# A change to a kernel

A Trainium2 kernel in raw Bass. Each change is traced through the code before it is run; then its result is given, and at the end why.

## The inputs

From the reference program:

~~~python
kernel_name = 'mk_gnn_ffn_d1_gnn_r8_e8e657'
~~~

The reference program's inputs, by name, type and shape:

~~~text
x: float32 [1250, 768]
src: int32 [40000]
dst: int32 [40000]
L0_gnn_W1: float32 [768, 1024]
L0_gnn_a_src1: float32 [4, 256]
L0_gnn_a_dst1: float32 [4, 256]
L0_gnn_b1: float32 [1024]
L0_gnn_g1: float32 [1024]
L0_gnn_be1: float32 [1024]
L0_gnn_Wr1: float32 [768, 1024]
L0_gnn_br1: float32 [1024]
L0_gnn_W2: float32 [1024, 768]
L0_gnn_a_src2: float32 [1, 768]
L0_gnn_a_dst2: float32 [1, 768]
L0_gnn_b2: float32 [768]
L0_gnn_g2: float32 [768]
L0_gnn_be2: float32 [768]
L0_gnn_Wr2: float32 [1024, 768]
L0_gnn_br2: float32 [768]
L0_ffn_Wqk: float32 [768, 1536]
L0_ffn_bqk: float32 [1536]
L0_ffn_Wv: float32 [3, 768, 256]
L0_ffn_bv: float32 [3, 256]
L0_ffn_conv_w: float32 [256, 1, 3]
L0_ffn_conv_b: float32 [256]
L0_ffn_glob: float32 [4, 256]
L0_ffn_pos_bias: float32 [64, 64]
L0_ffn_Wg1: float32 [768, 32]
L0_ffn_bg1: float32 [32]
L0_ffn_Wg2: float32 [32, 3]
L0_ffn_bg2: float32 [3]
L0_ffn_Wp: float32 [768, 768]
L0_ffn_bp: float32 [768]
~~~

## The kernel

This version passes the check below. Parts that the changes do not touch are left out, as marked.

~~~python
import concourse.bass as bass
from concourse import mybir
from contextlib import ExitStack
FP32 = mybir.dt.float32
FP32R = mybir.dt.float32r
FP16 = mybir.dt.float16
BF16 = mybir.dt.bfloat16
I32 = mybir.dt.int32
U16 = mybir.dt.uint16
ALU = mybir.AluOpType
ACT = mybir.ActivationFunctionType
AX = mybir.AxisListType
NODES, C_IN = 1250, 768
P = 128
NB = 10
NPAD = NB * P
KT = C_IN // P
HEADS, HID = 4, 256
HC = HEADS * HID
HKT = HC // P
EDGES, EDGE_P = 40000, 125
CHUNKS = EDGES // EDGE_P
GROUP = 4
# ... lines 24 to 28 left out
ABSENT = -1.0e30
BANK = 512
class Chain:
    def __init__(self, eng, sem, links=0, turn=0):
        self.eng, self.sem, self.links, self.turn, self.n = eng, sem, links, turn, 0
    def __call__(self, instruction):
        instruction.then_inc(self.sem, 1)
        self.n += 1
        self.eng.wait_ge(self.sem, self.turn * self.links + self.n)
    def end(self):
        assert self.n == self.links, self.n
# ... lines 40 to 45 left out
                def _(pool):
                    nc.clear_and_free_semaphores(sems)
    ctx.callback(clear)
    def sb(name, shape, dt):
        return ctx.enter_context(nc.sbuf_tensor(name, shape, dt))
    def ps(name, shape, dt=FP32):
        return ctx.enter_context(nc.psum_tensor(name, shape, dt))
    def sem(name):
        sems.append(nc.alloc_semaphore(name))
        return sems[-1]
    return sb, ps, sem
def blocks_by_two(eng):
    with eng.Fori(0, NB // 2) as turn:
        for u in (0, 1):
            yield turn * 2 + u, u, turn
def x_loads(b, u):
    return (b - u) * 8 + 16
def one_ahead(eng, early, late, done=0, peel=False):
# ... lines 64 to 77 left out
class PartedWeight:
    def __init__(self, sem, name, w, buffers, parts, kt):
        self.tiles = w.rearrange("(k p) n -> k p n", p=P)
# ... lines 81 to 116 stand in the diff
        table = sb("table", [1, 3, NB], I32)
        shifted = sb("shifted", [P, NPAD + (NB - 1) * P], BF16)
# ... lines 119 to 124 stand in the diff
        sums = [ps(f"sums{u}", [P, 3 * BANK]) for u in (0, 1)]
        stored = [sem(f"stored{u}") for u in (0, 1)]
# ... lines 127 to 132 stand in the diff
            return [eng.value_load(table[0:1, i, bass.ds(b, 1)], min_val=0, max_val=m)
                    for i, m in enumerate((GROUPS - 1, GROUPS, GROUPS * (NB - 1)))]
        def first_chunk(eng, first, i):
            return nc.s_assert_within(
                eng.snap((first + i) * GROUP), 0, CHUNKS - GROUP,
                skip_runtime_bounds_check_because="the table's ends lie within the groups")
# ... lines 139 to 155 left out
        def _(pool):
            pool.iota(upward[:, :], pattern=[[1, GROUPS], [0, GROUP]], base=1, channel_multiplier=0,
                      allow_small_or_imprecise_dtypes=True).then_inc(consts, 1)
            pool.iota(downward[:, :], pattern=[[-1, GROUPS], [0, GROUP]], base=GROUPS,
# ... lines 160 to 165 stand in the diff
                               compare_op=ALU.not_equal, fill=1.0, base=0, pattern=[[-1, P]],
                               channel_multiplier=1).then_inc(ids_ready, 1)
            pool.wait_ge(span_ready, 1)
            pool.partition_all_reduce(span_all[0:EDGE_P, :], span[0:EDGE_P, :], EDGE_P,
                                      bass.bass_isa.ReduceOp.max).then_inc(span_reduced, 1)
            for weight in parted:
                weight.low(pool)
        @block.vector
        def _(dve):
# ... lines 175 to 181 stand in the diff
            for b in range(NB):
                link(dve.tensor_scalar(member[:, :], block_f[:, :], float(b), None, ALU.is_equal))
# ... lines 184 to 189 left out
            end, start, groups, total = (row[0:1, i, :] for i in range(4))
# ... lines 191 to 202 left out
            dve.wait_ge(ids_ready, 1)
            with dve.Fori(0, NB) as b:
                first, groups, before = bounds(dve, b)
                with dve.Fori(0, groups) as i:
                    turn = before + i
                    slot = dve.snap((turn % 2) * GROUP)
# ... lines 209 to 217 stand in the diff
                    last.then_inc(hot_ready, 1)
        @block.tensor
        def _(pe):
            pe.sem_inc(slots_free, 2)
            pe.wait_ge(ids_ready, 3)
            pe.wait_ge(table_ready, 1)
            for b, u, _ in blocks_by_two(pe):
                first, groups, before = bounds(pe, b)
# ... lines 226 to 230 left out
                              skip_group_check=True)
                with pe.Fori(0, groups) as i:
# ... lines 233 to 238 stand in the diff
                            last = pe.matmul(sums[u][:, n:n + w], dst_hot[0:EDGE_P, bass.ds(slot + j, 1), :],
                                             src_hot[0:EDGE_P, bass.ds(slot + j, 1), n:n + w],
                                             start=False, stop=True, skip_group_check=True)
                    last.then_inc(slots_free, 1)
        @block.scalar
        def _(act):
            act.sem_inc(sums_free, 2)
# ... lines 246 to 256 stand in the diff
    stats_ready, root_ready, passed, count = pool_sems
    parts = width // 2 if width // 2 <= BANK else BANK
# ... lines 259 to 261 left out
    split_wait(dve, passed)
    dve.bn_aggr(stats[:, 0:2], stats[:, 8:8 + 6 * n]).then_inc(stats_ready, 1)
    dve.wait_ge(root_ready, count)
    return dve.tensor_scalar(out, value, stats[:, 0:1], stats[:, 3:4], ALU.subtract, ALU.mult)
def root(nc, pool, stats, eps_half, chain):
    chain(pool.tensor_tensor(stats[:, 2:3], stats[:, 1:2], eps_half[:, 0:1], ALU.add))
    return pool.tensor_tensor(stats[:, 3:4], stats[:, 2:3], eps_half[:, 1:2], ALU.pow)
def split_products(a, b):
# ... lines 270 to 291 stand in the diff
    PARTS = [(n, min(BANK, F - n)) for n in range(0, F, BANK)]
    with ExitStack() as ctx:
        sb, ps, sem = scope(nc, ctx)
        L = f"_p{heads}"
        skip_bias = sb("skip_bias" + L, [P, F], FP32)
        att = sb("att" + L, [P, 2, F], FP32)
        xt = [sb(f"xt{L}{u}", [P, C], FP32) for u in (0, 1)]
        xT = [[sb(f"xT{part}{L}{u}", [P, kt, P], FP32R) for part in (0, 1)] for u in (0, 1)]
        stats = [sb(f"stats{L}{u}", [P, 24], FP32) for u in (0, 1)]
# ... lines 301 to 304 left out
        parted = PartedWeight(sem, "late" + L, late_skips, [t[:, :] for t in out], skips, kt) if late_skips is not None else None
        ps_t = ps("ps_t" + L, [P, 2 * BANK])
# ... lines 307 to 316 left out
        x_in, res_in, skip_out = ([sem(f"{n}{L}{u}") for u in (0, 1)] for n in ("x_in", "res_in", "skip_out"))
        block = ctx.enter_context(nc.Block())
# ... lines 319 to 321 left out
        def _(sp):
            for b, u, _ in blocks_by_two(sp):
                sp.wait_ge(x_free, b + 1)
                sp.dma_start(xt[u][:, :], rows_of(x, b)).then_inc(x_in[u], 16)
        @block.gpsimd
        def _(pool):
# ... lines 328 to 333 left out
            if normalized:
                for b, u, _ in blocks_by_two(pool):
                    chain = Chain(pool, pool_order, 1, b)
# ... lines 337 to 339 left out
            if residual is not None:
                for b, u, _ in blocks_by_two(pool):
                    pool.wait_ge(skip_out[u], x_loads(b, u))
                    pool.dma_start(out[u][:, :], rows_of(residual, b)).then_inc(res_in[u], 16)
                    pool.wait_ge(res_in[u], x_loads(b, u))
                    pool.tensor_tensor(out[u][:, :], out[u][:, :], skip_bias[:, :], ALU.add).then_inc(biased, 1)
        @block.vector
        def _(dve):
# ... lines 348 to 361 stand in the diff
                                  xT[u][0][:, :, :], ALU.subtract).then_inc(xT_moved, 1)
            def finish(b, u):
# ... lines 364 to 376 left out
                if len(xl) == 2:
                    dve.wait_ge(low_kept, b + 1)
                    dve.tensor_tensor(xl[1][:, bass.ds(b, 1), :], ps_w[:, 0:F].unsqueeze(1),
                                      xl[0][:, bass.ds(b, 1), :], ALU.subtract).then_inc(product_free, 1)
                dve.wait_ge(skipped, b + 1)
                if residual is None:
                    dve.wait_ge(skip_out[u], x_loads(b, u))
                    dve.tensor_tensor(out[u][:, :], ps_s[:, 0:F], skip_bias[:, :], ALU.add).then_inc(skip_free, 1)
# ... lines 385 to 396 stand in the diff
            act.sem_inc(product_free, 1)
            act.sem_inc(skip_free, 1)
            act.sem_inc(row_free, 1)
            def move_xT(b, u):
                act.wait_ge(turned, b + 3)
                act.activation(xT[u][0][:, :, :], ps_t[:, 0:C].rearrange("p (k c) -> p k c", k=kt), ACT.Copy).then_inc(high_moved, 1)
# ... lines 403 to 420 left out
        def _(pe):
            pe.sem_inc(turned, 2)
            def transposes(b, u):
                if normalized:
                    pe.wait_ge(xn_ready, b + 1)
                else:
                    pe.wait_ge(x_in[u], x_loads(b, u))
                pe.wait_ge(xT_moved, b + 1)
                for k in range(kt):
                    last = pe.transpose(ps_t[:, k * P:(k + 1) * P], xt[u][:, k * P:(k + 1) * P], ident[:, :])
                last.then_inc(turned, 1)
                pe.wait_ge(turned, b + 3)
                pe.sem_inc(x_free, 1)
            def products(b, u):
                pe.wait_ge(xT_moved, b + 2)
                for to, of, free, done in ((ps_w, weights, product_free, product), (ps_s, skips, skip_free, skipped)):
# ... lines 437 to 445 left out
                    last.then_inc(done, 1)
# ... lines 447 to 449 left out
                          start=True, stop=True).then_inc(row_ready, 1)
# ... lines 451 to 457 stand in the diff
    PER_UNIT = -(-width // BANK)
    PER_BANK = max(1, BANK // width)
    SPLIT = len(xl) == 2
    def staged(eng, steps):
        longest = max(lag for lag, _ in steps)
        def tick(turn, j, first=-longest, end=UNITS):
# ... lines 464 to 468 left out
        for turn in range(peeled):
# ... lines 470 to 482 left out
    with ExitStack() as ctx:
        sb, ps, sem = scope(nc, ctx)
        L = f"_{heads}"
        rows = sb("rows" + L, [P, 3, F], FP32)
        bias_row, gain_row, shift_row = (rows[:, i, :] for i in range(3))
        edge_t = [sb(f"edge_t{L}{u}", [P, NPAD], U16) for u in (0, 1)]
        absent = [sb(f"absent{L}{u}", [P, NPAD], FP32) for u in range(min(2, heads))]
        present = [sb(f"present{L}{u}", [P, NPAD], FP32) for u in (0, 1)]
        steep = [sb(f"steep{L}{u}", [P, NPAD], FP32) for u in (0, 1)]
        flat = [sb(f"flat{L}{u}", [P, NPAD], FP32) for u in (0, 1)]
        weight = [sb(f"weight{L}{u}", [P, NPAD], FP32) for u in (0, 1)]
        weight_T = [[sb(f"weight_T{part}{L}{u}", [P, NB, P], FP32R if SPLIT else FP32)
# ... lines 495 to 499 left out
        stats = [sb(f"stats{L}{u}", [P, 24], FP32) for u in (0, 1)]
        ps_t = [ps(f"ps_t{L}{u}", [P, 3 * BANK]) for u in (0, 1)]
        ps_o = ps("ps_o" + L, [P, 2 * BANK])
        (rows_in, absent_ready, present_ready, order_max, max_ready, steep_ready, flat_ready, larger_ready,
         weight_ready, order_total, inverse_ready, turned, high_ready, T_ready, summed, sums_free, biased,
         order_stats, passed, stats_ready, pool_order, root_ready, scaled_out, gained, shifted_out, h_free,
         h_ready) = (
            sem(n + L) for n in (
# ... lines 508 to 510 left out
                "stats_ready", "pool_order", "root_ready", "scaled_out", "gained", "shifted_out", "h_free",
                "h_ready"))
# ... lines 513 to 523 stand in the diff
                sp.wait_ge(h_free, b + 1)
# ... lines 525 to 536 stand in the diff
        def _(pool):
            pool.wait_ge(rows_in, 48)
            def finish(b, u, then_bias):
                chain = Chain(pool, pool_order, 3, b)
                pool.wait_ge(stats_ready, b + 1)
# ... lines 542 to 554 left out
            with pool.Fori(0, NB // 2 - 1) as turn:
# ... lines 556 to 568 stand in the diff
                u, bu, c = j % 2, j // heads % 2, cols[j % 2]
                no_edge = absent[bu % len(absent)]
                if head == 0:
                    dve.wait_ge(edges_in[bu], x_loads(b, bu))
                    dve.tensor_scalar(no_edge[:, :], edge_t[bu][:, :], 0.0, ABSENT, ALU.is_equal, ALU.mult).then_inc(absent_ready, 1)
                    dve.wait_ge(absent_ready, b + 1)
                    split_wait(dve, passed)
                dve.wait_ge(flat_ready, unit + 1)
                split_wait(dve, passed)
                dve.tensor_tensor_reduce(out=present[u][:, :], in0=src_row[:, head, :], in1=no_edge[:, :],
                                         scale=1.0, scalar=2 * ABSENT, op0=ALU.add, op1=ALU.max,
                                         accum_out=c[:, 0:1]).then_inc(present_ready, 1)
            def biases(b, head, unit, j):
                c = cols[j % 2]
                dve.wait_ge(present_ready, unit + 1)
                link = Chain(dve, order_max, 2, unit)
# ... lines 585 to 613 left out
            def low_part(b, head, unit, j):
                u = j % 2
                dve.wait_ge(high_ready, unit + 1)
                dve.tensor_tensor(weight_T[u][1][:, :, :], ps_t[u][:, 0:NPAD].rearrange("p (s d) -> p s d", d=P),
                                  weight_T[u][0][:, :, :], ALU.subtract).then_inc(T_ready, 1)
# ... lines 619 to 651 left out
        def _(act):
# ... lines 653 to 657 left out
            def exponentials(b, head, unit, j):
                u = j % 2
                act.wait_ge(max_ready, unit + 1)
# ... lines 661 to 666 stand in the diff
                act.wait_ge(turned, unit + 3)
                act.activation(weight_T[u][0][:, :, :], ps_t[u][:, 0:NPAD].rearrange("p (s d) -> p s d", d=P),
                               ACT.Copy).then_inc(high_ready if SPLIT else T_ready, 1)
            def take(b, head, unit, j):
                bu = j // heads % 2
# ... lines 672 to 684 left out
            def store(b, head, unit, j):
                if head != heads - 1:
                    return
                bu = j // heads % 2
                act.wait_ge(h_ready, b + 1)
                act.dma_start(rows_of(out, b), h[bu][:, :]).then_inc(h_out[bu], 16)
            def scale(b, head, unit, j):
                if head != heads - 1:
                    return
                bu = j // heads % 2
                act.wait_ge(root_ready, b + 1)
                act.activation(h[bu][:, :], h[bu][:, :], ACT.Identity, scale=stats[bu][:, 3:4],
                               bias=stats[bu][:, 5:6]).then_inc(scaled_out, 1)
# ... lines 698 to 704 stand in the diff
        def _(pe):
            pe.sem_inc(turned, 2)
            pe.sem_inc(summed, 2 * PER_UNIT)
            def turn_weights(b, head, unit, j):
                u = j % 2
                pe.wait_ge(weight_ready, unit + 3)
# ... lines 711 to 730 left out
class ThirdsOfWeights:
    def __init__(self, sem, name, buffers, parts):
        self.buffers, self.parts = buffers, parts
        self.loaded = [sem(f"{name}_loaded{u}") for u in (0, 1)]
        self.high_done, self.split = sem(name + "_high_done"), sem(name + "_split")
    def start(self, sp):
        sp.sem_inc(self.split, 2)
    def load(self, sp, turn, sources, first=0):
        for g in range(first, first + len(sources)):
            sp.wait_ge(self.split, turn * 3 + (2, 1, 3)[g])
            sp.dma_start(self.buffers[g % 2], sources[g - first]).then_inc(self.loaded[g % 2], 16)
    def high(self, act, turn, g):
        act.wait_ge(self.loaded[g % 2], 16 * (turn + 1 if g == 1 else turn * 2 + 1 + g // 2))
        act.activation(self.parts[0][:, g, :, :], self.buffers[g % 2], ACT.Copy).then_inc(self.high_done, 1)
    def low(self, pool, turn):
        for g in range(3):
            pool.wait_ge(self.high_done, turn * 3 + g + 1)
            pool.tensor_tensor(self.parts[1][:, g, :, :], self.buffers[g % 2], self.parts[0][:, g, :, :],
                               ALU.subtract).then_inc(self.split, 1)
    def wait(self, eng, turn):
        eng.wait_ge(self.split, turn * 3 + 5)
def expert_weights(wqk, wv, e):
    qk = wqk.rearrange("(k p) (g e c) -> g p k e c", p=P, g=2, e=EXPERTS)
# ... lines 754 to 764 stand in the diff
        gate_w2 = sb("gate_w2", [GATE, EXPERTS], FP32)
        gate_b2 = sb("gate_b2", [P, 1, EXPERTS], FP32)
        hidden = sb("gate_hidden", [GATE, NPAD], FP32)
# ... lines 768 to 787 stand in the diff
            pool.wait_ge(cleared, 1)
            pool.dma_start(gate_w1[:, :, 0:GATE], w1.rearrange("(k p) n -> p k n", p=P)).then_inc(gates_in, 16)
# ... lines 790 to 862 stand in the diff
                                 gate_w2[:, :], start=True, stop=True)
            last.then_inc(logits_done, 1)
        @block.scalar
        def _(act):
            act.sem_inc(moved, 2)
            thirds.start(act)
# ... lines 869 to 878 stand in the diff
            act.activation(hidden[:, :], ps_h[0:GATE, 0:NPAD], ACT.Relu, bias=gate_b1[:, :]).then_inc(hidden_ready, 1)
            thirds.load(act, 0, expert_weights(wqk, wv, 0)[2:3], first=2)
            thirds.high(act, 0, 2)
# ... lines 882 to 906 left out
def run_experts(nc, xnT, wqk, bqk, wv, bv, conv_w, conv_b, w_out, w, buffers, gate, share, ident, y):
    CT = HD // P
# ... lines 909 to 912 left out
        sb, ps, sem = scope(nc, ctx)
# ... lines 914 to 917 left out
        raw = sb("raw_q", [P, CT, NODES + 2], FP32)
# ... lines 919 to 937 left out
        block = ctx.enter_context(nc.Block())
        @block.sync
        def _(sp):
            sp.dma_start(qk_bias[:, :, :, :], bqk.rearrange("(g e c p) -> p g e c", g=2, e=EXPERTS, c=CT, p=P),
                         allow_slow_non_contiguous=True).then_inc(loaded, 16)
            sp.dma_start(v_bias[:, :, :].rearrange("p e c -> p (e c)"), bv.rearrange("e c -> (e c)").partition_broadcast(P)).then_inc(loaded, 16)
            sp.dma_start(taps[:, 0, :, :], conv_w.rearrange("(c p) o t -> p c (o t)", p=P)).then_inc(loaded, 16)
            sp.dma_start(tap_bias[:, 0, :], conv_b.rearrange("(c p) -> p c", p=P),
                         allow_slow_non_contiguous=True).then_inc(loaded, 16)
            thirds.start(sp)
            with sp.Fori(0, EXPERTS - 1) as e:
                thirds.load(sp, e, expert_weights(wqk, wv, e + 1))
            thirds.load(sp, EXPERTS - 1, [w_out.rearrange("(k p) (g c) -> g p k c", p=P, g=3)[g] for g in range(3)])
# ... lines 951 to 1114 left out
        sb, ps, sem = scope(nc, ctx)
# ... lines 1116 to 1118 left out
        xt = [sb(f"xt_o{u}", [P, C_IN], FP32) for u in (0, 1)]
        out_t = [sb(f"out_t{u}", [P, C_IN], FP32) for u in (0, 1)]
        ps_t, ps_o = ps("ps_t_o", [P, 2 * BANK]), [ps(f"ps_o_o{u}", [P, 2 * BANK]) for u in (0, 1)]
        loaded, y_ready, turned, high_moved, moved, product, taken, out_ready = (
            sem(n + "_o") for n in ("loaded", "y_ready", "turned", "high_moved", "moved", "product", "taken",
                                    "out_ready"))
        x_in, stored = ([sem(f"{n}_o{u}") for u in (0, 1)] for n in ("x_in", "stored"))
        block = ctx.enter_context(nc.Block())
# ... lines 1127 to 1129 left out
        def _(sp):
            sp.dma_start(bias_row[:, :], bias.partition_broadcast(P)).then_inc(loaded, 16)
            for u in (0, 1):
                sp.sem_inc(stored[u], 16)
            for b, u, _ in blocks_by_two(sp):
                sp.wait_ge(out_ready, b + 1)
                sp.dma_start(xt[u][:, :], rows_of(x, b)).then_inc(x_in[u], 16)
        @block.gpsimd
        def _(pool):
            for b, u, _ in blocks_by_two(pool):
                pool.wait_ge(turned, b + 1)
                pool.tensor_copy(yt[u][:, :], y[:, bass.ds(b, 1), :].rearrange("p b c -> p (b c)")).then_inc(y_ready, 1)
# ... lines 1142 to 1144 left out
            def transposes(b, u):
                pe.wait_ge(y_ready, b + 1)
                pe.wait_ge(moved, b + 1)
                for k in range(KT):
                    last = pe.transpose(ps_t[:, k * P:(k + 1) * P], yt[u][:, k * P:(k + 1) * P], ident[:, :])
                last.then_inc(turned, 1)
# ... lines 1151 to 1179 left out
            def low_part(b, u):
                dve.wait_ge(high_moved, b + 1)
                dve.tensor_tensor(yT[u][1][:, :, :], ps_t[:, 0:C_IN].rearrange("p (k c) -> p k c", k=KT),
                                  yT[u][0][:, :, :], ALU.subtract).then_inc(moved, 1)
# ... lines 1184 to 1191 left out
def gnn_then_experts(nc, x, src, dst, W1, a_src1, a_dst1, b1, g1, be1, Wr1, br1, W2, a_src2, a_dst2, b2, g2, be2,
# ... lines 1193 to 1196 left out
    skip1, h1, skip2, x2 = (blocks(nc.dram_tensor(name, [NPAD, c], FP32).ap()) for name, c in (
        ("skip1", HC), ("h1", HC), ("skip2", C_IN), ("x2", C_IN)))
    with ExitStack() as ctx:
        sb, _, sem = scope(nc, ctx)
        ident, ones, eps_half = sb("ident", [P, P], FP32), sb("ones", [P, P], FP32), sb("eps_half", [P, 3], FP32)
        cleared = sem("cleared")
        with nc.Block() as block:
            @block.gpsimd
            def _(pool):
                pool.memset(ident[:, :], 0.0).then_inc(cleared, 1)
                pool.memset(ones[:, :], 1.0)
                pool.memset(eps_half[:, 0:1], LN_EPS)
                pool.memset(eps_half[:, 1:2], -0.5)
                pool.memset(eps_half[:, 2:3], -1.0)
                pool.wait_ge(cleared, 1)
                pool.affine_select(out=ident[:, :], in_=ident[:, :], compare_op=ALU.not_equal, fill=1.0, base=0,
                                   pattern=[[-1, P]], channel_multiplier=1)
        counts = nc.dram_tensor("counts", [NB, P, NPAD], U16).ap()
        with ExitStack() as graph:
            g_sb, _, _ = scope(nc, graph)
            shared = [g_sb(f"weight_{part}", [P, KT * HC], FP32R) for part in ("high", "low")]
            for (layer, kt, heads, width, feats, residual, w, a_src, a_dst, bias, gain, shift, w_skip, b_skip, skip,
# ... lines 1219 to 1221 left out
                F = heads * width
                weights = [t[:, :].rearrange("p (k n) -> p k n", k=kt) for t in shared]
                with ExitStack() as one:
                    l_sb, _, _ = scope(nc, one)
                    xl = ([l_sb("xl1", [P, NB, F], FP32)] if layer == 1 else
                          [l_sb(f"xl2_{part}", [P, NB, F], FP32R) for part in ("high", "low")])
                    src_row = l_sb(f"src_row{layer}", [P, heads, NPAD], FP32)
                    dst_col = l_sb(f"dst_col{layer}", [P, NB, heads], FP32)
                    with ExitStack() as skip_weights:
                        s_sb, _, _ = scope(nc, skip_weights)
                        skips = [s_sb(f"skips{layer}_{part}", [P, kt, F], FP32R) for part in ("high", "low")]
# ... lines 1233 to 1245 stand in the diff
        share = sb("share", [P, EXPERTS, NB], FP32)
        y = sb("y", [P, NB, C_IN], FP32)
# ... lines 1248 to 1254 stand in the diff
    "W1", "a_src1", "a_dst1", "b1", "g1", "be1", "Wr1", "br1", "W2", "a_src2", "a_dst2", "b2", "g2", "be2", "Wr2",
    "br2")] + ["L0_ffn_" + n for n in ("Wqk", "bqk", "Wv", "bv", "conv_w", "conv_b", "Wg1", "bg1", "Wg2", "bg2",
# ... lines 1257 to 1275 left out
~~~

## The check

Each version is built for the chip and then run in the instruction-level simulator with its race detector on. The run must end, and the outputs must be finite and agree with the reference within bounds. A version can fail by a data race, a semaphore race, a deadlock, NaN or inf, wrong values, a read of memory that it has not written, or a refusal by the build. The simulator fills memory that was never written with NaN and refuses most reads of bytes that still belong to an earlier tile.

## Change 1, to the kernel above

~~~diff
--- before.py
+++ after.py
@@ -81,36 +81,39 @@
         self.buffers, self.parts, self.kt = buffers, parts, kt
         self.loaded = [sem(f"{name}_loaded{u}") for u in (0, 1)]
         self.high_done, self.split = sem(name + "_high_done"), sem(name + "_split")
-    def each(self, eng):
+    def each(self, eng, step):
         with eng.Fori(0, self.kt // 2) as turn:
             for u in (0, 1):
-                yield turn * 2 + u, u
+                step(eng, turn * 2 + u, u)
+    def load_tile(self, eng, k, u):
+        eng.wait_ge(self.split, k + 1)
+        eng.dma_start(self.buffers[u], self.tiles[bass.ds(k, 1), :, :].rearrange("k p n -> (k p) n")
+                      ).then_inc(self.loaded[u], 16)
+    def high_tile(self, act, k, u):
+        act.wait_ge(self.loaded[u], x_loads(k, u))
+        act.activation(self.parts[0][:, bass.ds(k, 1), :], self.buffers[u].unsqueeze(1), ACT.Copy
+                       ).then_inc(self.high_done, 1)
+    def low_tile(self, eng, k, u):
+        eng.wait_ge(self.high_done, k + 1)
+        eng.tensor_tensor(self.parts[1][:, bass.ds(k, 1), :], self.buffers[u].unsqueeze(1),
+                          self.parts[0][:, bass.ds(k, 1), :], ALU.subtract).then_inc(self.split, 1)
     def load(self, eng):
         eng.sem_inc(self.split, 2)
-        for k, u in self.each(eng):
-            eng.wait_ge(self.split, k + 1)
-            eng.dma_start(self.buffers[u], self.tiles[bass.ds(k, 1), :, :].rearrange("k p n -> (k p) n")
-                          ).then_inc(self.loaded[u], 16)
+        self.each(eng, self.load_tile)
     def high(self, act):
-        for k, u in self.each(act):
-            act.wait_ge(self.loaded[u], x_loads(k, u))
-            act.activation(self.parts[0][:, bass.ds(k, 1), :], self.buffers[u].unsqueeze(1), ACT.Copy
-                           ).then_inc(self.high_done, 1)
+        self.each(act, self.high_tile)
     def low(self, eng):
-        for k, u in self.each(eng):
-            eng.wait_ge(self.high_done, k + 1)
-            eng.tensor_tensor(self.parts[1][:, bass.ds(k, 1), :], self.buffers[u].unsqueeze(1),
-                              self.parts[0][:, bass.ds(k, 1), :], ALU.subtract).then_inc(self.split, 1)
+        self.each(eng, self.low_tile)
     def wait(self, pe):
         pe.wait_ge(self.split, self.kt + 2)
 def count_edges(nc, src, dst, counts, weights, buffers):
     with ExitStack() as ctx:
         sb, ps, sem = scope(nc, ctx)
         src_i, dst_i = sb("src_i", [EDGE_P, CHUNKS], I32), sb("dst_i", [EDGE_P, CHUNKS], I32)
-        src_f, dst_f = sb("src_f", [EDGE_P, CHUNKS], FP32), sb("dst_f", [EDGE_P, CHUNKS], FP32)
-        block_i, block_f = sb("block_i", [EDGE_P, CHUNKS], I32), sb("block_f", [EDGE_P, CHUNKS], FP32)
-        upward, downward = sb("upward", [EDGE_P, CHUNKS], FP32), sb("downward", [EDGE_P, CHUNKS], FP32)
-        member, masked = sb("member", [EDGE_P, CHUNKS], FP32), sb("masked", [EDGE_P, CHUNKS], FP32)
+        src_f = sb("src_f", [EDGE_P, CHUNKS], FP32)
+        block_i, block_f = sb("block_i", [EDGE_P, CHUNKS], I32), sb("block_f", [EDGE_P, CHUNKS], BF16)
+        upward, downward = sb("upward", [EDGE_P, CHUNKS], BF16), sb("downward", [EDGE_P, CHUNKS], BF16)
+        member, masked = sb("member", [EDGE_P, CHUNKS], BF16), sb("masked", [EDGE_P, CHUNKS], BF16)
         node_ids = sb("node_ids", [P, NPAD], FP16)
         span, span_all = sb("span", [P, 2 * NB], FP32), sb("span_all", [P, 2 * NB], FP32)
         row = sb("row", [1, 4, NB], FP32)
@@ -119,6 +122,8 @@
         AT = (NB - 1) * P
         src_hot = sb("src_hot", [P, 2 * GROUP, NPAD], BF16)
         dst_hot = sb("dst_hot", [P, 2 * GROUP, P], BF16)
+        minus_dst, one = sb("minus_dst", [EDGE_P, CHUNKS], FP32), sb("one", [P, 1], FP32)
+        distance = sb("distance", [P, 2 * GROUP, P], BF16)
         count_t = [sb(f"count_t{u}", [P, NPAD], U16) for u in (0, 1)]
         parted = [PartedWeight(sem, f"weight{i}", w, buffers, parts, w.shape[0] // P)
                   for i, (w, parts) in enumerate(weights)]
@@ -127,6 +132,7 @@
         edges_in, consts, ids_ready = sem("edges_in"), sem("consts"), sem("ids_ready")
         span_ready, span_reduced, table_ready = sem("span_ready"), sem("span_reduced"), sem("table_ready")
         hot_ready, slots_free = sem("hot_ready"), sem("slots_free")
+        distance_ready, dst_ready, minus_ready = sem("distance_ready"), sem("dst_ready"), sem("minus_ready")
         sums_free, order = sem("sums_free"), sem("order0")
         block = ctx.enter_context(nc.Block())
         def bounds(eng, b):
@@ -160,6 +166,7 @@
                       channel_multiplier=0, allow_small_or_imprecise_dtypes=True).then_inc(consts, 1)
             pool.iota(node_ids[:, :], pattern=[[1, NPAD]], base=0, channel_multiplier=0,
                       allow_small_or_imprecise_dtypes=True).then_inc(ids_ready, 1)
+            pool.memset(one[:, :], 1.0)
             pool.memset(shifted[:, :], 0.0).then_inc(ids_ready, 1)
             pool.wait_ge(ids_ready, 2)
             pool.affine_select(out=shifted[:, AT:AT + P], in_=shifted[:, AT:AT + P],
@@ -175,7 +182,7 @@
             link = Chain(dve, order)
             dve.wait_ge(edges_in, 32)
             link(dve.tensor_copy(src_f[:, :], src_i[:, :]))
-            link(dve.tensor_copy(dst_f[:, :], dst_i[:, :]))
+            dve.tensor_scalar(minus_dst[:, :], dst_i[:, :], -1.0, None, ALU.mult).then_inc(minus_ready, 1)
             link(dve.tensor_single_scalar(block_i[:, :], dst_i[:, :], 7, ALU.arith_shift_right))
             link(dve.tensor_copy(block_f[:, :], block_i[:, :]))
             dve.wait_ge(consts, 2)
@@ -209,9 +216,6 @@
                     chunk = first_chunk(dve, first, i)
                     dve.wait_ge(slots_free, turn + 1)
                     for j in range(GROUP):
-                        dve.tensor_scalar(
-                            dst_hot[0:EDGE_P, bass.ds(slot + j, 1), :], node_ids[0:EDGE_P, bass.ds(b * P, P)],
-                            dst_f[:, bass.ds(chunk + j, 1)], None, ALU.is_equal)
                         last = dve.tensor_scalar(
                             src_hot[0:EDGE_P, bass.ds(slot + j, 1), :], node_ids[0:EDGE_P, :],
                             src_f[:, bass.ds(chunk + j, 1)], None, ALU.is_equal)
@@ -233,6 +237,7 @@
                     turn = before + i
                     slot = pe.snap((turn % 2) * GROUP)
                     pe.wait_ge(hot_ready, turn + 1)
+                    pe.wait_ge(dst_ready, turn + 1)
                     for j in range(GROUP):
                         for n in range(0, NPAD, BANK):
                             w = min(BANK, NPAD - n)
@@ -246,11 +251,29 @@
             for weight in parted:
                 weight.high(act)
             act.wait_ge(table_ready, 1)
-            for b, u, _ in blocks_by_two(act):
+            act.wait_ge(minus_ready, 1)
+            act.wait_ge(ids_ready, 3)
+            def destinations(b, u):
+                first, groups, before = bounds(act, b)
+                with act.Fori(0, groups) as i:
+                    turn = before + i
+                    slot = act.snap((turn % 2) * GROUP)
+                    chunk = first_chunk(act, first, i)
+                    act.wait_ge(slots_free, turn + 1)
+                    for j in range(GROUP):
+                        last = act.activation(
+                            distance[0:EDGE_P, bass.ds(slot + j, 1), :], node_ids[0:EDGE_P, bass.ds(b * P, P)].unsqueeze(1),
+                            ACT.Square, bias=minus_dst[:, bass.ds(chunk + j, 1)])
+                    last.then_inc(distance_ready, 1)
+                    act.wait_ge(distance_ready, turn + 1)
+                    act.activation(dst_hot[0:EDGE_P, bass.ds(slot, GROUP), :], distance[0:EDGE_P, bass.ds(slot, GROUP), :],
+                                   ACT.Relu, bias=one[0:EDGE_P, :], scale=-1.0).then_inc(dst_ready, 1)
+            def take(b, u):
                 first, groups, before = bounds(act, b)
                 act.wait_ge(slots_free, before + groups + 2)
                 act.wait_ge(stored[u], x_loads(b, u))
                 act.activation(count_t[u][:, :], sums[u][:, 0:NPAD], ACT.Copy).then_inc(sums_free, 1)
+            one_ahead(act, destinations, take)
 def split_wait(eng, passed):
     eng.sem_inc(passed, 1)
 def normalize(nc, dve, pool_sems, link, value, stats, out, width):
@@ -270,22 +293,6 @@
     if len(a) == 1:
         return [(a[0], b[0])]
     return [(a[0], b[0]), (a[0], b[1]), (a[1], b[0])]
-def split_weight(nc, w, parts):
-    with ExitStack() as ctx:
-        sb, ps, sem = scope(nc, ctx)
-        raw_w = [sb(f"raw{u}", [P, w.shape[1]], FP32) for u in (0, 1)]
-        parted = PartedWeight(sem, "alone", w, [t[:, :] for t in raw_w], parts, w.shape[0] // P)
-        block = ctx.enter_context(nc.Block())
-        @block.sync
-        def _(sp):
-            parted.load(sp)
-            parted.wait(sp)
-        @block.scalar
-        def _(act):
-            parted.high(act)
-        @block.vector
-        def _(dve):
-            parted.low(dve)
 def project(nc, kt, heads, width, normalized, x, residual, weights, skips, late_skips, b_skip, a_src, a_dst, ident,
             ones, eps_half, xl, src_row, dst_col, skip):
     F, C = heads * width, kt * P
@@ -348,14 +355,13 @@
             if normalized:
                 dve.sem_inc(x_free, 2)
             dve.wait_ge(rows_in, 48)
-            def prepare(b, u):
+            def norm(b, u):
                 if normalized:
                     link = Chain(dve, order, 2, b)
                     dve.wait_ge(x_in[u], x_loads(b, u))
                     normalize(nc, dve, (stats_ready, root_ready, passed, b + 1), link, xt[u][:, :], stats[u],
                               xt[u][:, :], C).then_inc(xn_ready, 1)
                     link.end()
-                low_part(b, u)
             def low_part(b, u):
                 dve.wait_ge(high_moved, b + 1)
                 dve.tensor_tensor(xT[u][1][:, :, :], ps_t[:, 0:C].rearrange("p (k c) -> p k c", k=kt),
@@ -385,12 +391,20 @@
                 else:
                     dve.wait_ge(biased, b + 1)
                     dve.tensor_tensor(out[u][:, :], ps_s[:, 0:F], out[u][:, :], ALU.add).then_inc(skip_free, 1)
+            norm(0, 0)
+            norm(1, 1)
+            low_part(0, 0)
             if parted:
-                prepare(0, 0)
                 parted.low(dve)
-                one_ahead(dve, prepare, finish, done=1)
-            else:
-                one_ahead(dve, prepare, finish)
+            with dve.Fori(0, NB // 2 - 1) as turn:
+                for u in (0, 1):
+                    b = turn * 2 + u
+                    low_part(b + 1, 1 - u)
+                    norm(b + 2, u)
+                    finish(b, u)
+            low_part(NB - 1, 1)
+            finish(NB - 2, 0)
+            finish(NB - 1, 1)
         @block.scalar
         def _(act):
             act.sem_inc(xT_moved, 1)
@@ -451,7 +465,8 @@
             if not normalized:
                 pe.sem_inc(x_free, 2)
             one_ahead(pe, transposes, products, peel=True)
-def attend(nc, heads, width, relu, counts, xl, src_row, dst_col, bias, gain, shift, eps_half, ident, skip, out):
+def attend(nc, heads, width, relu, counts, xl, src_row, dst_col, bias, gain, shift, eps_half, ident, skip, out,
+           next_weight=None, next_parts=None):
     UNITS = 2 * heads
     F = heads * width
     BANKS = -(-F // BANK)
@@ -513,11 +528,14 @@
         skip_in = [sem(f"skip_in{L}{u}") for u in (0, 1)]
         h_out = [sem(f"h_out{L}{u}") for u in (0, 1)]
         edges_in = [sem(f"edges_in{L}{u}") for u in (0, 1)]
+        parted = None
+        if next_weight is not None:
+            assert next_weight.shape[0] // P == NB - 2
+            raw_w = [sb(f"raw_w{u}", [P, next_weight.shape[1]], FP32)[:, :] for u in (0, 1)]
+            parted = PartedWeight(sem, "next_weight", next_weight, raw_w, next_parts, NB - 2)
         block = ctx.enter_context(nc.Block())
         @block.sync
         def _(sp):
-            for i, r in enumerate((bias, gain, shift)):
-                sp.dma_start(rows[:, i, :], r.partition_broadcast(P)).then_inc(rows_in, 16)
             def load_edges(b, u):
                 sp.dma_start(edge_t[u][:, :], rows_of(counts, b)).then_inc(edges_in[u], 16)
             def load_skip(b, u):
@@ -525,12 +543,18 @@
                 sp.dma_start(skip_t[u][:, :], rows_of(skip, b)).then_inc(skip_in[u], 16)
             for b in (0, 1):
                 load_edges(b, b)
+            for i, r in enumerate((bias, gain, shift)):
+                sp.dma_start(rows[:, i, :], r.partition_broadcast(P)).then_inc(rows_in, 16)
+            if parted:
+                sp.sem_inc(parted.split, 2)
             with sp.Fori(1, NB // 2) as turn:
                 for u in (0, 1):
                     b = turn * 2 + u
                     sp.wait_ge(weight_ready, (b - 1) * heads + 2)
                     load_edges(b, u)
                     load_skip(b - 2, u)
+                    if parted:
+                        parted.load_tile(sp, b - 2, u)
             for b in (NB - 2, NB - 1):
                 load_skip(b, b % 2)
         @block.gpsimd
@@ -556,13 +580,14 @@
                 for u in (0, 1):
                     b = turn * 2 + u
                     finish(b, u, lambda: add_bias(b + 1, 1 - u))
+                    if parted:
+                        parted.low_tile(pool, b, u)
             finish(NB - 2, 0, lambda: add_bias(NB - 1, 1))
             finish(NB - 1, 1, lambda: None)
         @block.vector
         def _(dve):
             dve.sem_inc(h_free, 2)
             dve.sem_inc(flat_ready, 2)
-            dve.wait_ge(rows_in, 48)
             def term(b, head):
                 return dst_col[:, bass.ds(b, 1), head:head + 1].rearrange("p b h -> p (b h)")
             def largest(b, head, unit, j):
@@ -661,6 +686,9 @@
                 act.activation(steep[u][:, :], present[u][:, :], ACT.Exp, bias=cols[u][:, 3:4]).then_inc(steep_ready, 1)
                 act.wait_ge(weight_ready, unit + 1)
                 act.activation(flat[u][:, :], present[u][:, :], ACT.Exp, bias=cols[u][:, 4:5], scale=SLOPE).then_inc(flat_ready, 1)
+            def high_weight(b, head, unit, j):
+                if parted and head == 1 and not isinstance(b, int):
+                    parted.high_tile(act, b - 2, j // heads % 2)
             def move_T(b, head, unit, j):
                 u = j % 2
                 act.wait_ge(summed, unit * PER_UNIT + PER_UNIT)
@@ -698,7 +726,8 @@
             if heads == 1:
                 staged(act, [(4, scale), (0, exponentials), (1, move_T), (4, store), (2, take)])
             else:
-                staged(act, [(3, move_T), (6, scale), (0, exponentials), (4, take), (7, store)])
+                staged(act, [(3, move_T), (6, scale), (0, exponentials), (4, take), (7, store),
+                             (0, high_weight)])
             for u in (0, 1):
                 act.wait_ge(h_out[u], 16 * (NB // 2 + 1))
         @block.tensor
@@ -754,11 +783,10 @@
     v = wv.rearrange("e (k p) c -> p k e c", p=P)
     return [t.rearrange("p k e c -> p k (e c)") for t in (
         qk[0, :, :, bass.ds(e, 1), :], qk[1, :, :, bass.ds(e, 1), :], v[:, :, bass.ds(e, 1), :])]
-def turn_tokens(nc, x, ident, eps_half, xnT, wqk, wv, w_parts, buffers, w1, b1, w2, b2, logits):
+def turn_tokens(nc, x, xt, ident, eps_half, xnT, wqk, wv, w_parts, buffers, w1, b1, w2, b2, logits):
     with ExitStack() as ctx:
         sb, ps, sem = scope(nc, ctx)
-        xt = [sb(f"xt_n{u}", [P, C_IN], FP32) for u in (0, 1)]
-        stats = [sb(f"stats_n{u}", [P, 24], FP32) for u in (0, 1)]
+        stats = sb("stats_n", [P, NB, 24], FP32)
         gate_w1 = sb("gate_w1", [P, KT, P], FP32)
         gate_parts = [sb(f"gate_w1_{part}", [P, KT, P], FP32R) for part in ("high", "low")]
         gate_b1 = sb("gate_b1", [GATE, 1], FP32)
@@ -768,20 +796,21 @@
         ps_t = [ps(f"ps_t_n{u}", [P, 2 * BANK]) for u in (0, 1)]
         ps_h = ps("ps_hidden", [P, 3 * BANK])
         ps_g = ps("ps_gate", [P, BANK])
-        (x_free, stats_ready, root_ready, pool_order, xn_ready, turned, high_moved, moved, order, passed,
+        (stats_ready, mean_scaled, root_ready, pool_order, xn_ready, turned, high_moved, moved, order,
          cleared, gates_in, gate_high, gate_split, hidden_done, hidden_ready, logits_done) = (
             sem(n + "_n") for n in (
-                "x_free", "stats_ready", "root_ready", "pool_order", "xn_ready", "turned", "high_moved",
-                "moved", "order", "passed", "cleared", "gates_in", "gate_high", "gate_split",
-                "hidden_done", "hidden_ready", "logits_done"))
-        x_in = [sem(f"x_in_n{u}") for u in (0, 1)]
+                "stats_ready", "mean_scaled", "root_ready", "pool_order", "xn_ready", "turned", "high_moved",
+                "moved", "order", "cleared", "gates_in", "gate_high", "gate_split", "hidden_done",
+                "hidden_ready", "logits_done"))
+        x_in = sem("x_in_n")
         thirds = ThirdsOfWeights(sem, "first", buffers, w_parts)
         block = ctx.enter_context(nc.Block())
         @block.sync
         def _(sp):
-            for b, u, _ in blocks_by_two(sp):
-                sp.wait_ge(x_free, b + 1)
-                sp.dma_start(xt[u][:, :], x[bass.ds(b, 1), :, :].rearrange("b p c -> (b p) c")).then_inc(x_in[u], 16)
+            for b in range(NB):
+                if b > 1:
+                    sp.wait_ge(x_in, 16 * (b - 1))
+                sp.dma_start(xt[:, b, :], x[b, :, :]).then_inc(x_in, 16)
         @block.gpsimd
         def _(pool):
             pool.memset(gate_w1[:, :, :], 0.0).then_inc(cleared, 1)
@@ -790,73 +819,63 @@
             pool.dma_start(gate_b1[:, :], b1.unsqueeze(1)).then_inc(gates_in, 16)
             pool.dma_start(gate_w2[:, :], w2).then_inc(gates_in, 16)
             pool.dma_start(gate_b2[:, 0, :], b2.partition_broadcast(P)).then_inc(gates_in, 16)
-            for b, u, _ in blocks_by_two(pool):
-                chain = Chain(pool, pool_order, 1, b)
+            for b in range(NB):
+                chain = Chain(pool, pool_order, 2, b)
                 pool.wait_ge(stats_ready, b + 1)
-                root(nc, pool, stats[u], eps_half, chain).then_inc(root_ready, 1)
+                chain(root(nc, pool, stats[:, b, :], eps_half, chain))
                 chain.end()
+                pool.tensor_tensor(stats[:, b, 4:5], stats[:, b, 0:1], stats[:, b, 3:4], ALU.mult).then_inc(mean_scaled, 1)
+                pool.wait_ge(mean_scaled, b + 1)
+                pool.tensor_tensor(stats[:, b, 5:6], stats[:, b, 4:5], eps_half[:, 2:3], ALU.mult).then_inc(root_ready, 1)
             thirds.low(pool, 0)
         @block.vector
         def _(dve):
-            dve.sem_inc(x_free, 2)
-            def statistics(b, u):
-                dve.wait_ge(x_in[u], x_loads(b, u))
+            def statistics(b):
+                dve.wait_ge(x_in, 16 * (b + 1))
                 for i in (0, 1):
-                    last = dve.bn_stats(stats[u][:, 8 + 6 * i:14 + 6 * i], xt[u][:, i * C_IN // 2:(i + 1) * C_IN // 2])
+                    last = dve.bn_stats(stats[:, b, 8 + 6 * i:14 + 6 * i], xt[:, b, i * C_IN // 2:(i + 1) * C_IN // 2])
                 last.then_inc(order, 1)
                 dve.wait_ge(order, b + 1)
-                split_wait(dve, passed)
-                dve.bn_aggr(stats[u][:, 0:2], stats[u][:, 8:20]).then_inc(stats_ready, 1)
-            def shift(b, u):
-                dve.wait_ge(root_ready, b + 1)
-                dve.tensor_scalar(xt[u][:, :], xt[u][:, :], stats[u][:, 0:1], stats[u][:, 3:4],
-                                  ALU.subtract, ALU.mult).then_inc(xn_ready, 1)
-            def low_part(b, u):
+                dve.bn_aggr(stats[:, b, 0:2], stats[:, b, 8:20]).then_inc(stats_ready, 1)
+            def low_part(b):
                 dve.wait_ge(high_moved, b + 1)
-                dve.tensor_tensor(xnT[1][:, :, bass.ds(b * P, P)], ps_t[u][:, 0:C_IN].rearrange("p (k c) -> p k c", k=KT),
-                                  xnT[0][:, :, bass.ds(b * P, P)], ALU.subtract).then_inc(moved, 1)
-            def gate_low():
-                dve.wait_ge(gate_high, 1)
-                dve.tensor_tensor(gate_parts[1][:, :, :], gate_w1[:, :, :], gate_parts[0][:, :, :],
-                                  ALU.subtract).then_inc(gate_split, 1)
-            statistics(0, 0)
-            shift(0, 0)
-            gate_low()
-            statistics(1, 1)
-            with dve.Fori(0, NB // 2 - 1) as turn:
-                for u in (0, 1):
-                    b = turn * 2 + u
-                    shift(b + 1, 1 - u)
-                    low_part(b, u)
-                    statistics(b + 2, u)
-            shift(NB - 1, 1)
-            low_part(NB - 2, 0)
-            low_part(NB - 1, 1)
+                dve.tensor_tensor(xnT[1][:, :, b * P:(b + 1) * P], ps_t[b % 2][:, 0:C_IN].rearrange("p (k c) -> p k c", k=KT),
+                                  xnT[0][:, :, b * P:(b + 1) * P], ALU.subtract).then_inc(moved, 1)
+            for b in range(3):
+                statistics(b)
+            dve.wait_ge(gate_high, 1)
+            dve.tensor_tensor(gate_parts[1][:, :, :], gate_w1[:, :, :], gate_parts[0][:, :, :],
+                              ALU.subtract).then_inc(gate_split, 1)
+            for b in range(NB):
+                low_part(b)
+                if b + 3 < NB:
+                    statistics(b + 3)
             dve.wait_ge(logits_done, 1)
             dve.tensor_tensor(logits[:, :, :], ps_g[:, 0:NB * EXPERTS].rearrange("p (b e) -> p b e", b=NB),
                               gate_b2[:, :, :].broadcast_to([P, NB, EXPERTS]), ALU.add)
         @block.tensor
         def _(pe):
             pe.sem_inc(turned, 2)
-            def transposes(b, u):
+            def transposes(b):
                 pe.wait_ge(xn_ready, b + 1)
                 pe.wait_ge(moved, b + 1)
                 for k in range(KT):
-                    last = pe.transpose(ps_t[u][:, k * P:(k + 1) * P], xt[u][:, k * P:(k + 1) * P], ident[:, :])
+                    last = pe.transpose(ps_t[b % 2][:, k * P:(k + 1) * P], xt[:, b, k * P:(k + 1) * P], ident[:, :])
                 last.then_inc(turned, 1)
-                pe.wait_ge(turned, b + 3)
-                pe.sem_inc(x_free, 1)
-            def gate_hidden(b, u):
+            def gate_hidden(b):
                 pe.wait_ge(moved, b + 3)
                 pairs = split_products(gate_parts, xnT)
                 for k in range(KT):
                     for i, (left, right) in enumerate(pairs):
-                        last = pe.matmul(ps_h[:, bass.ds(b * P, P)], left[:, k, :], right[:, k, bass.ds(b * P, P)],
+                        last = pe.matmul(ps_h[:, b * P:(b + 1) * P], left[:, k, :], right[:, k, b * P:(b + 1) * P],
                                          start=(k == 0 and i == 0), stop=(k == KT - 1 and i == len(pairs) - 1))
                 last.then_inc(hidden_done, 1)
-            transposes(0, 0)
+            transposes(0)
             pe.wait_ge(gate_split, 1)
-            one_ahead(pe, transposes, gate_hidden, done=1)
+            for b in range(1, NB):
+                transposes(b)
+                gate_hidden(b - 1)
+            gate_hidden(NB - 1)
             pe.wait_ge(hidden_ready, 1)
             for b in range(NB):
                 last = pe.matmul(ps_g[:, b * EXPERTS:(b + 1) * EXPERTS], hidden[:, b * P:(b + 1) * P],
@@ -869,10 +888,19 @@
             thirds.load(act, 0, expert_weights(wqk, wv, 0)[0:2])
             act.wait_ge(gates_in, 64)
             act.activation(gate_parts[0][:, :, :], gate_w1[:, :, :], ACT.Copy).then_inc(gate_high, 1)
-            for b, u, _ in blocks_by_two(act):
+            def shift(b):
+                act.wait_ge(root_ready, b + 1)
+                act.activation(xt[:, b, :], xt[:, b, :], ACT.Identity, scale=stats[:, b, 3:4],
+                               bias=stats[:, b, 5:6]).then_inc(xn_ready, 1)
+            def high_part(b):
                 act.wait_ge(turned, b + 3)
-                act.activation(xnT[0][:, :, bass.ds(b * P, P)], ps_t[u][:, 0:C_IN].rearrange("p (k c) -> p k c", k=KT),
+                act.activation(xnT[0][:, :, b * P:(b + 1) * P], ps_t[b % 2][:, 0:C_IN].rearrange("p (k c) -> p k c", k=KT),
                                ACT.Copy).then_inc(high_moved, 1)
+            shift(0)
+            for b in range(NB):
+                if b + 1 < NB:
+                    shift(b + 1)
+                high_part(b)
             for g in (0, 1):
                 thirds.high(act, 0, g)
             act.wait_ge(hidden_done, NB)
@@ -1233,13 +1261,12 @@
                         if layer == 1:
                             count_edges(nc, src, dst, counts, [(w, weights), (w_skip, skips)],
                                         [xl[0][:, u, :] for u in (0, 1)])
-                        else:
-                            split_weight(nc, w, weights)
                         project(nc, kt, heads, width, layer == 1, feats, residual, weights, skips,
                                 None if layer == 1 else w_skip, b_skip, a_src, a_dst, ident, ones, eps_half,
                                 xl, src_row, dst_col, skip)
+                    following = (W2, [t[:, :].rearrange("p (k n) -> p k n", k=HKT) for t in shared]) if layer == 1 else ()
                     attend(nc, heads, width, layer == 1, counts, xl, src_row, dst_col, bias, gain, shift,
-                           eps_half, ident, skip, result)
+                           eps_half, ident, skip, result, *following)
         xnT = [sb(f"xnT_{part}", [P, KT, NPAD], FP32R) for part in ("high", "low")]
         w_parts = [sb(f"w_expert_{part}", [P, 3, KT, HD], FP32R) for part in ("high", "low")]
         gate = sb("gate", [P, NB, EXPERTS], FP32)
@@ -1248,7 +1275,7 @@
         with ExitStack() as experts:
             e_sb, _, _ = scope(nc, experts)
             buffers = [e_sb(f"w_raw{u}", [P, KT, HD], FP32)[:, :, :] for u in (0, 1)]
-            turn_tokens(nc, x2, ident, eps_half, xnT, Wqk, Wv, w_parts, buffers, Wg1, bg1, Wg2, bg2, gate)
+            turn_tokens(nc, x2, y, ident, eps_half, xnT, Wqk, Wv, w_parts, buffers, Wg1, bg1, Wg2, bg2, gate)
             run_experts(nc, xnT, Wqk, bqk, Wv, bv, conv_w, conv_b, Wp, w_parts, buffers, gate, share, ident, y)
         project_out(nc, y, w_parts, bp, x2, ident, out)
 _INS = (["x", "src", "dst"] + ["L0_gnn_" + n for n in (
~~~

### Trace

1. The hunks in order.
 - `PartedWeight`: the loop bodies become `load_tile`, `high_tile`, `low_tile`; `each` calls a step.
 - `count_edges`: `dst_f` goes; `block_f`, `upward`, `downward`, `member`, `masked` turn BF16; new `minus_dst`, `one`, `distance`; new semaphores `distance_ready`, `dst_ready`, `minus_ready`. ScalarE now builds `dst_hot`, one block ahead.
 - `split_weight` goes.
 - `project`: DVE order becomes `norm` two ahead, `low_part` one ahead.
 - `attend`: the next layer's weight is loaded and split through `raw_w`; `rows` loads move after the edges; DVE's `rows_in` wait goes.
 - `turn_tokens`: `xt` is `y` [P, NB, 768]; `stats` is [P, NB, 24]; one `x_in` replaces two; `shift` moves to ScalarE.
 - Top level: `following`, and `y` is passed.

2. `PartedWeight`. Tile k waits `split >= k + 1` after an initial 2. k=0 and 1 pass at once, k=2 needs 3 (low 0), k=7 needs 8 (low 5). `x_loads(k, u)` gives 16, 16, 32. Same counts as before the edit.

3. BF16 in `count_edges`. Block numbers reach 9, `GROUPS` is 320/4 = 80, and member values are 0 or 1. Integers to 256 are exact in bf16, so products up to 80 survive. `span` stays FP32.

4. One-hot values. `Square(node - dst)` is 0 on a match and at least 1 otherwise; rounding to bf16 keeps that. `Relu(1 - d)` gives 1 or 0. Node ids to 1279 are exact in FP16. `minus_dst` is written by DVE with `minus_ready`, and ScalarE waits for 1. `one` is memset on Pool ahead of the `shifted` memset, and ScalarE waits `ids_ready >= 3`; each Q7 core works in its own order, so that count covers `one`.

5. Slot reuse. At turn t both writers wait `slots_free >= t + 1`, which is 2 initial plus t-1 finished groups, so group t-2 is done. PE waits both `hot_ready` and `dst_ready` at t+1. `distance` for slot t%2 was read by the Relu of turn t-2, whose increment PE needed first. Is `take` one block late a deadlock? `destinations(b+1)` needs PE inside block b+1; `sums_free` holds 2 + b after `take(b-1)`, enough for alternate buffers under a b+2 wait. PE's exact wait is in left-out lines. No cycle appears in the printed ones.

6. `project`. Trips: `norm(0)`, `norm(1)`, `low_part(0)`; b=0: `low_part(1)`, `norm(2)`, `finish(0)`; b=7: `low_part(8)`, `norm(9)`, `finish(7)`; then `low_part(9)`, `finish(8)`, `finish(9)`. `norm(2)` needs load 2, which needs `x_free >= 3`, so `transposes(0)`; that needs `xn_ready` 1 and `xT_moved` 1, both present. `transposes(1)` needs `xT_moved` 2, from `low_part(0)`. The chain `order` counts 2 per block in sequence. `xT[1-u][1]` is rewritten after `finish(b-1)`, as under the earlier order. Closed.

7. `attend` weights. W2 has 1024 rows: 8 tiles, equal to NB-2; 8×768 = 6144 fits the `shared` row of 6×1024. SP loads tile b-2 for b = 2..9. ScalarE's `high_tile(b-2)` runs only in the dynamic turns, at head 1. Pool's `low_tile(b)` follows `finish(b)` and waits for high b, done at block b+2 head 1. `scale(b)` sits at unit 4b+3+6 = 4(b+2)+1, the same tick, ahead of `high_weight`, so `finish(b)` can proceed. `scale(b+1)` comes four units later. No cycle, given one peeled turn (the bounds are left out).

8. Space in `attend`, layer 1, printed tensors: `shared` 49152, `xl1` 40960, `src_row` 20480, `dst_col` 160, `ident`, `ones` and `eps_half` 1036, `rows` 12288, `edge_t` 5120, the ten score buffers 51200, `stats` 192, new `raw_w` 6144. That is 186732. `weight_T`, at 5120 each, gives 10240 if one part is kept. `skip_t` and `h` lie in left-out lines; if each is two rows of 4096, the sum is 213356 against about 212,800. The total hangs on undisplayed sizes, so a refusal is possible but not established.

9. `turn_tokens` arithmetic. Chain of 2: one inside `root`, one around it. Columns 4 and 5 become mean/std and its negative through `eps_half[:, 2:3]` = -1.0. ScalarE writes `xt[:, b, :]` after `root_ready`, which follows DVE's reads of it. `transposes(b)` waits `moved >= b + 1`, with 2 initially (`gate_hidden(0)`'s b+3 agrees), so `low_part(b-2)` has released `ps_t[b % 2]`. `statistics` three ahead only delays DVE.

10. `turn_tokens` loads. SP runs:
 `if b > 1: sp.wait_ge(x_in, 16 * (b - 1))`
 `sp.dma_start(xt[:, b, :], x[b, :, :]).then_inc(x_in, 16)`.
 DMA 0 and DMA 1 are issued with no wait, both on `x_in`. DVE waits `x_in >= 16` for block 0. Can other increments meet it? The Trainium skill's DMA page says each transfer's 16 comes as separate increments from engines that finish independently, and that two DMAs in flight on one semaphore let the lower threshold pass before the first has landed. With 15 engines of DMA 0 and one of DMA 1 done, the count is 16 while part of block 0 is missing. No ordering on SP's queue closes this: the same page says completion is not FIFO per issuing engine.

11. Middle trip: b=5 waits for 64. With DMAs 0 to 4 issued that count does not imply any particular four are complete, and DVE's wait for block 4, 80, can overlap DMA 5's increments. Last: block 9 waits for 160, the full total, which is sound. Waits 16 to 144 are not. The removed pair `x_in[u]`, with SP held by `x_free`, gave each count a single transfer in flight. The SP throttle limits how many are outstanding, to two nominally, but two suffice for the ambiguity.

12. Consequence: `bn_stats` of block 0 reads `xt[:, 0, 0:384]` under a wait that DMA 1 can help satisfy. The wait is ambiguous on every schedule, because nothing orders DMA 1 behind DVE's wait.

13. Weighing. The one-hot handover, the `project` order and the weight split close. The layer 1 space sum is near the limit but rests on left-out sizes. The fault shown by printed lines is `x_in` shared by two loads in flight, and it should be reported as a wait that different increments can meet. A stale read of `xt` would follow from the same fault.

Verdict before the run: it fails with a semaphore race (chance of passing: 27 in 100).

### Result

The version was refused by the build.

~~~text
AssertionError: ran out of SBUF while allocating tensor raw_w1 (dt.float32[128, 768]); need 3072B, have 2400B (base=226944, top=229344)
  line 1300, in kernel: gnn_then_experts(nc, *args)
  line 1268, in gnn_then_experts: attend(nc, heads, width, layer == 1, counts, xl, src_row, dst_col, bias, gain, shift,
  line 534, in attend: raw_w = [sb(f"raw_w{u}", [P, next_weight.shape[1]], FP32)[:, :] for u in (0, 1)]
  line 50, in sb: return ctx.enter_context(nc.sbuf_tensor(name, shape, dt))
~~~

## Trying a fix

The message concerns the SBUF: tensor raw_w1 needs 3072 bytes per partition, while 229344 - 226944 leaves 2400, a shortfall of 672. Step 8 suspected this limit but left it open. The line that sets it off is the `raw_w` list in `attend`, whose two rows of 768 FP32 take 6144 bytes beside the layer's other tensors; raw_w0 already fitted. A repair has to give up 672 bytes. One buffer for both parities frees 3072, but tile k may then load only after low k-1, so `parted.split` must start at 1. Separately, step 10's race on `x_in` stands: loads 0 and 1 share a count and neither is ordered behind the other. It is mended with one semaphore per parity.

~~~diff
--- before.py
+++ after.py
@@ -532,5 +532,5 @@
         if next_weight is not None:
             assert next_weight.shape[0] // P == NB - 2
-            raw_w = [sb(f"raw_w{u}", [P, next_weight.shape[1]], FP32)[:, :] for u in (0, 1)]
+            raw_w = [sb("raw_w", [P, next_weight.shape[1]], FP32)[:, :]] * 2
             parted = PartedWeight(sem, "next_weight", next_weight, raw_w, next_parts, NB - 2)
         block = ctx.enter_context(nc.Block())
@@ -547,5 +547,5 @@
                 sp.dma_start(rows[:, i, :], r.partition_broadcast(P)).then_inc(rows_in, 16)
             if parted:
-                sp.sem_inc(parted.split, 2)
+                sp.sem_inc(parted.split, 1)
             with sp.Fori(1, NB // 2) as turn:
                 for u in (0, 1):
@@ -803,5 +803,5 @@
                 "moved", "order", "cleared", "gates_in", "gate_high", "gate_split", "hidden_done",
                 "hidden_ready", "logits_done"))
-        x_in = sem("x_in_n")
+        x_in = [sem(f"x_in_n{u}") for u in (0, 1)]
         thirds = ThirdsOfWeights(sem, "first", buffers, w_parts)
         block = ctx.enter_context(nc.Block())
@@ -810,6 +810,6 @@
             for b in range(NB):
                 if b > 1:
-                    sp.wait_ge(x_in, 16 * (b - 1))
-                sp.dma_start(xt[:, b, :], x[b, :, :]).then_inc(x_in, 16)
+                    sp.wait_ge(x_in[b % 2], 16 * (b // 2))
+                sp.dma_start(xt[:, b, :], x[b, :, :]).then_inc(x_in[b % 2], 16)
         @block.gpsimd
         def _(pool):
@@ -832,5 +832,5 @@
         def _(dve):
             def statistics(b):
-                dve.wait_ge(x_in, 16 * (b + 1))
+                dve.wait_ge(x_in[b % 2], 16 * (b // 2 + 1))
                 for i in (0, 1):
                     last = dve.bn_stats(stats[:, b, 8 + 6 * i:14 + 6 * i], xt[:, b, i * C_IN // 2:(i + 1) * C_IN // 2])
~~~

The space closes with 2400 bytes to spare. Load k waits for `split >= k + 1`, now k finished lows, so the buffer has been read. Low k-1 follows `finish(k-1)` and high k-1 at block k+1, while high k comes at block k+2, so no cycle shows. On each `x_in`, load b follows the full count of load b-2. Left-out staging and faults hidden behind the refusal remain the main risk. Chance of passing: 70 in 100.

The patched version passed the check.

The run confirms that the patched version builds and passes the simulator; it was not run on a chip. The patch cures the space fault and gives up loading a tile while the one before is split. "`parted.split` must start at 1" is too strong: a wait for one more count would order the loads too, and a narrower raw tile is another way to save space. The `x_in` hunk was not tested alone.

## Why change 1 failed

The rule is the allocator's and comes from the message: a new tensor must fit in the bytes left between base, where the tensors still open end, and top. `following` passes `W2` only in layer 1, so it is that layer's `attend` that overflows. Before the change the weight's raw rows belonged to `split_weight`, a scope that closed before layer 2's `project` began, so they never stood beside the score buffers.

On a chip. The build refuses this version, so no program exists and nothing reaches a chip.

The trace in hindsight. Step 8 went wrong in leaving its sum undecided. It reached 213356 against about 212,800, more than 500 bytes over, and closed with "a refusal is possible but not established". The widths it treated as open follow from use: `skip_t[u][:, :]` and `h[bu][:, :]` are moved by plain DMAs to or from DRAM tensors of 1024 FP32 columns, two buffers each, and layer 1 is not `SPLIT`. Small tensors and padding could only add to that sum. If the 16 KiB scratch lies below base (likely), the message implies 213632 needed against 212960.

Step 13 then ranked the `x_in` fault first, though a refusal by the build comes before any wait can be judged.

Steps 10 to 12 rest on the DMA page's account of two transfers in flight on one semaphore, and the lines support the fault, but it was never run. Step 12's reason is short by half: an increment that a wait did not count races only when it is ordered neither after the wait nor after the increments that the wait counted. DMA 1 is ordered after neither. In the patched version `x_in` is one semaphore per parity, and SP issues the next load on it only after the full count of the one before, so the second order holds.

To carry over. When a change adds tensors to a scope already near the SBUF limit, add up every open tensor in bytes, deduce undisplayed widths from the lines that use them, and let a sum over the limit outrank any fault that needs a run.
